# Attention units of the transformer block: score tiles brought forward, placed between the next projections, and the timing of the softmax reciprocals

A Trainium2 kernel in raw Bass, reviewed for correctness before it was run.

## The reference

~~~python
import numpy as np
import jax
import jax.numpy as jnp
def _softmax(x, axis=-1):
    return jax.nn.softmax(x, axis=axis)
def _gelu(x):
    return jax.nn.gelu(x, approximate=True)
def _silu(x):
    return jax.nn.silu(x)
def _sigmoid(x):
    return jax.nn.sigmoid(x)
def _layernorm(x, axis=-1, eps=1e-05):
    m = jnp.mean(x, axis=axis, keepdims=True)
    v = jnp.var(x, axis=axis, keepdims=True)
    return (x - m) / jnp.sqrt(v + eps)
def _scatter_add(tgt, idx, src, axis=0):
    return tgt.at[idx].add(src)
def _segment_sum(src, seg, n):
    return jax.ops.segment_sum(src, seg, n)
kernel_name = 'mk_hybrid_d1_jaxref_r4_43a904'
def setup_inputs(seed: int=0):
    np.random.seed(seed)
    _w = jnp.asarray
    def _L0_attn_a_setup():
        import jax, jax.numpy as jnp
        import numpy as np
        HIDDEN = 512
        NUM_HEADS = 16
        HEAD_DIM = HIDDEN // NUM_HEADS
        key = jax.random.key(seed)
        ks = jax.random.split(key, 5)
        B, S, H = (2, 512, HIDDEN)
        qkv_bound = float(np.sqrt(6.0 / (H + 3 * H)))
        out_bound = float(np.sqrt(6.0 / (H + H)))
        return {'x': jax.random.normal(ks[0], (B, S, H), dtype=jnp.float32), 'W_qkv': jax.random.uniform(ks[1], (3 * H, H), minval=-qkv_bound, maxval=qkv_bound, dtype=jnp.float32), 'b_qkv': jnp.zeros((3 * H,), dtype=jnp.float32), 'W_out': jax.random.uniform(ks[2], (H, H), minval=-out_bound, maxval=out_bound, dtype=jnp.float32), 'b_out': jnp.zeros((H,), dtype=jnp.float32)}
    _L0_attn_a_in = _L0_attn_a_setup()
    def _L0_attn_b_setup():
        import jax, jax.numpy as jnp
        import numpy as np
        B, T, C = (4, 512, 512)
        NUM_HEADS = 16
        HEAD_SIZE = C // NUM_HEADS
        key = jax.random.key(seed)
        ks = jax.random.split(key, 5)
        scale = 0.02
        return {'x': jax.random.normal(ks[0], (B, T, C), dtype=jnp.float32), 'w_qkv': jax.random.normal(ks[1], (C, 3 * NUM_HEADS * HEAD_SIZE), dtype=jnp.float32) * scale, 'b_qkv': jax.random.normal(ks[2], (3 * NUM_HEADS * HEAD_SIZE,), dtype=jnp.float32) * scale, 'w_proj': jax.random.normal(ks[3], (NUM_HEADS * HEAD_SIZE, C), dtype=jnp.float32) * scale, 'b_proj': jax.random.normal(ks[4], (C,), dtype=jnp.float32) * scale}
    _L0_attn_b_in = _L0_attn_b_setup()
    def _L0_ffn_setup():
        import jax, jax.numpy as jnp
        import numpy as np
        DIM_IN = 512
        DIM_HIDDEN = 2048
        key = jax.random.key(seed)
        k_x, k_g, k_u, k_d = jax.random.split(key, 4)
        s_in = 1.0 / np.sqrt(DIM_IN)
        s_hid = 1.0 / np.sqrt(DIM_HIDDEN)
        x = jax.random.normal(k_x, (4, 512, DIM_IN), dtype=jnp.float32)
        w_gate = jax.random.uniform(k_g, (DIM_HIDDEN, DIM_IN), jnp.float32, -s_in, s_in)
        w_up = jax.random.uniform(k_u, (DIM_HIDDEN, DIM_IN), jnp.float32, -s_in, s_in)
        w_down = jax.random.uniform(k_d, (DIM_IN, DIM_HIDDEN), jnp.float32, -s_hid, s_hid)
        return {'x': x, 'w_gate': w_gate, 'w_up': w_up, 'w_down': w_down}
    _L0_ffn_in = _L0_ffn_setup()
    _d = {'L0_attn_a_x': _L0_attn_a_in['x'], 'L0_attn_a_W_qkv': _L0_attn_a_in['W_qkv'], 'L0_attn_a_b_qkv': _L0_attn_a_in['b_qkv'], 'L0_attn_a_W_out': _L0_attn_a_in['W_out'], 'L0_attn_a_b_out': _L0_attn_a_in['b_out'], 'L0_attn_b_w_qkv': _L0_attn_b_in['w_qkv'], 'L0_attn_b_b_qkv': _L0_attn_b_in['b_qkv'], 'L0_attn_b_w_proj': _L0_attn_b_in['w_proj'], 'L0_attn_b_b_proj': _L0_attn_b_in['b_proj'], 'L0_ffn_w_gate': _L0_ffn_in['w_gate'], 'L0_ffn_w_up': _L0_ffn_in['w_up'], 'L0_ffn_w_down': _L0_ffn_in['w_down']}
    _x0 = _d['L0_attn_a_x']
    _d['L0_attn_a_x'] = jax.random.normal(jax.random.fold_in(jax.random.key(seed), 1), (2, 1024, 512), dtype=_x0.dtype)
    del _x0
    return _d
def reference(L0_attn_a_x, L0_attn_a_W_qkv, L0_attn_a_b_qkv, L0_attn_a_W_out, L0_attn_a_b_out, L0_attn_b_w_qkv, L0_attn_b_b_qkv, L0_attn_b_w_proj, L0_attn_b_b_proj, L0_ffn_w_gate, L0_ffn_w_up, L0_ffn_w_down):
    def _L0_attn_a_ref(x, W_qkv, b_qkv, W_out, b_out):
        import jax, jax.numpy as jnp
        import numpy as np
        HIDDEN = 512
        NUM_HEADS = 16
        HEAD_DIM = HIDDEN // NUM_HEADS
        B, S, H = x.shape
        qkv = x @ W_qkv.T + b_qkv
        q, k, v = jnp.split(qkv, 3, axis=-1)
        def to_heads(t):
            return t.reshape(B, S, NUM_HEADS, HEAD_DIM).transpose(0, 2, 1, 3)
        q, k, v = (to_heads(q), to_heads(k), to_heads(v))
        scale = HEAD_DIM ** (-0.5)
        scores = jnp.einsum('bnqd,bnkd->bnqk', q, k) * scale
        causal = jnp.triu(jnp.ones((S, S), dtype=bool), k=1)
        scores = jnp.where(causal, -jnp.inf, scores)
        attn = jax.nn.softmax(scores, axis=-1)
        out = jnp.einsum('bnqk,bnkd->bnqd', attn, v)
        out = out.transpose(0, 2, 1, 3).reshape(B, S, H)
        return out @ W_out.T + b_out
    def _L0_attn_b_ref(x, w_qkv, b_qkv, w_proj, b_proj):
        import jax, jax.numpy as jnp
        import numpy as np
        B, T, C = (4, 512, 512)
        NUM_HEADS = 16
        HEAD_SIZE = C // NUM_HEADS
        b, t, c = x.shape
        h, d = (NUM_HEADS, HEAD_SIZE)
        qkv = x @ w_qkv + b_qkv
        q, k, v = jnp.split(qkv, 3, axis=-1)
        q = q.reshape(b, t, h, d).transpose(0, 2, 1, 3)
        k = k.reshape(b, t, h, d).transpose(0, 2, 1, 3)
        v = v.reshape(b, t, h, d).transpose(0, 2, 1, 3)
        scores = jnp.einsum('bhqd,bhkd->bhqk', q, k) * d ** (-0.5)
        causal = jnp.tril(jnp.ones((t, t), dtype=bool))
        scores = jnp.where(causal, scores, jnp.float32(-jnp.inf))
        attn = jax.nn.softmax(scores, axis=-1)
        out = jnp.einsum('bhqk,bhkd->bhqd', attn, v)
        out = out.transpose(0, 2, 1, 3).reshape(b, t, h * d)
        return out @ w_proj + b_proj
    def _L0_ffn_ref(x, w_gate, w_up, w_down):
        import jax, jax.numpy as jnp
        import numpy as np
        DIM_IN = 512
        DIM_HIDDEN = 2048
        gate = jnp.einsum('bsd,hd->bsh', x, w_gate)
        up = jnp.einsum('bsd,hd->bsh', x, w_up)
        gated = jax.nn.silu(gate) * up
        return jnp.einsum('bsh,dh->bsd', gated, w_down)
    x = L0_attn_a_x
    x = x + _L0_attn_a_ref(_layernorm(x, axis=-1), L0_attn_a_W_qkv, L0_attn_a_b_qkv, L0_attn_a_W_out, L0_attn_a_b_out)
    x = x + _L0_ffn_ref(_layernorm(x, axis=-1), L0_ffn_w_gate, L0_ffn_w_up, L0_ffn_w_down)
    x = x + _L0_attn_b_ref(_layernorm(x, axis=-1), L0_attn_b_w_qkv, L0_attn_b_b_qkv, L0_attn_b_w_proj, L0_attn_b_b_proj)
    x = x + _L0_ffn_ref(_layernorm(x, axis=-1), L0_ffn_w_gate, L0_ffn_w_up, L0_ffn_w_down)
    return x
_drawn_inputs = setup_inputs
def setup_inputs(seed=0):
    import zlib
    import numpy as np
    out = dict(_drawn_inputs(seed))
    spreads = {'L0_attn_a_b_qkv': (0.0, 0.1), 'L0_attn_a_b_out': (0.0, 0.1)}
    factors = {'L0_attn_b_b_qkv': 6.516, 'L0_attn_b_b_proj': 2.991}
    for name, (base, spread) in spreads.items():
        noise = np.random.default_rng([zlib.crc32(name.encode()), seed]).standard_normal(out[name].shape)
        drawn = base * np.exp(spread * noise) if base else spread * noise
        out[name] = jnp.asarray(drawn.astype(out[name].dtype))
    for name, factor in factors.items():
        out[name] = (out[name] * factor).astype(out[name].dtype)
    return out
~~~

## The kernel before

This version passed the check below.

Parts that the change does not touch are left out, as marked.

~~~python
from contextlib import ExitStack
import concourse.bass as bass
from concourse import mybir
F32 = mybir.dt.float32
F32R = mybir.dt.float32r
BF16 = mybir.dt.bfloat16
ALU = mybir.AluOpType
ACT = mybir.ActivationFunctionType
P = 128
BATCH, TOKENS, DIM, HIDDEN, HEADS = 2, 1024, 512, 2048, 16
LAYERS = 2
HEAD = DIM // HEADS
SCALE = float(HEAD) ** -0.5
EPS = 1e-5
KT = DIM // P
TT = TOKENS // P
CHUNK = 512
CT = CHUNK // P
CHUNKS = TOKENS // CHUNK
GH = P // HEAD
GROUPS = HEADS // GH
UNITS = GROUPS * CHUNKS
BLOCK = 256
BT = BLOCK // P
BLOCKS = HIDDEN // BLOCK
STEPS = BLOCKS * CHUNKS
SLOT = 1024
V_SLOTS, QK_SLOT0, WO_SLOT0, FFN_SLOT0 = (0, 1), 2, 2 + GROUPS, 4 + GROUPS
SLOTS = FFN_SLOT0 + 3 * BLOCKS
SPLIT_BEFORE = {1: QK_SLOT0 + 2, 2: QK_SLOT0 + 3, 3: WO_SLOT0, 4: WO_SLOT0 + 1, 5: FFN_SLOT0, 7: FFN_SLOT0 + 1}
LOAD_BESIDE = {1: WO_SLOT0, 2: WO_SLOT0 + 1, 3: FFN_SLOT0, 4: FFN_SLOT0 + 1, 6: FFN_SLOT0 + 2}
PLACES = 5
LENT_PLACES = (0, 1)
ATTN_PLACES = (2, 4, 3, 3, 2, 4, 3, 2)
FFN_PLACES = (4, 1, 0, 3, 2)
AHEAD = QK_SLOT0 + 1
def place(i):
    return ATTN_PLACES[i] if i < FFN_SLOT0 else FFN_PLACES[(i - FFN_SLOT0) % PLACES]
def slot_before(i):
    return max((j for j in range(i) if place(j) == place(i)), default=None)
def unit(u):
    return u // CHUNKS, u % CHUNKS
def key_tiles(u):
    return CT * (unit(u)[1] + 1)
def downs_after(s):
    return {0: (0,), 1: (), STEPS - 2: (s - 1, s), STEPS - 1: (s,)}.get(s, (s - 1,))
EARLY = {1: 2, 3: 11, 5: 11, 7: 14}
def beside(u):
    if u == UNITS - 1:
        return [("op", t) for t in range(CT)] + [("ln2", 0), ("ln2", 1)]
    tiles = [("s1", u + 1, s) for s in range(GH * CT)][EARLY.get(u + 1, 0):]
    ahead = [("s1", u + 2, s) for s in range(EARLY.get(u + 2, 0))]
    return tiles + ahead[:1] + [("mt", u + 1)] + ahead[1:]
def points(u):
    if u == UNITS - 1:
        return [9, 11, 13, 15, 22, 25]
    n = len(beside(u)) - sum(BETWEEN.get(u, ()))
    first = FIRST[unit(u)[1]]
    return [first + i * (4 * (key_tiles(u) - 1) - TAIL - first) // n for i in range(n)]
SIDE_UNITS = (2, *range(3, UNITS, 2))
SIDE_ORDER = [("v", t) for t in range(CT, TT)] + [(w, u) for u in SIDE_UNITS for w in "qk"]
SIDE = {name: n for n, name in enumerate(SIDE_ORDER)}
SIDE_USES = len(SIDE)
def ring_order():
    yield from (("ln1", 0), ("ln1", 1), *(("v", t) for t in range(CT)))
    yield from (("q", 0), ("ln1", 2), ("k", 0), ("ln1", 3), ("q", 1), ("k", 1))
    for u in range(-1, UNITS):
        if 0 <= u < UNITS - 2 and u + 2 not in SIDE_UNITS:
            yield from (("q", u + 2), ("k", u + 2))
        yield from beside(u)
    yield ("gu", 0, 0)
    yield from (("op", t) for t in range(CT, TT))
    yield from (("gu", 0, 1), ("ln2", 2), ("ln2", 3))
    yield from (("gu", s, t) for s in range(1, STEPS) for t in range(BT))
TAKE_AFTER = (8, 17)
RECIPS = 8
AFTER_STORE = 2
BETWEEN = {0: (2, 1, 2, 1), 1: (2, 2, 2, 2), 3: (2, 2, 2, 2), 5: (2, 2, 2, 2)}
LO_BEFORE = {0: (2, 5), 1: (2, 6), 3: (2, 6), 5: (2, 6)}
RECIPS_BETWEEN = 6
FIRST = (0, 1)
TAIL = 1
RING = {name: n for n, name in enumerate(ring_order())}
RING_USES = len(RING)
assert RING_USES % 2 == 0 and SLOTS % 2 == 0
J_BASE = [sum(key_tiles(v) for v in range(u)) for u in range(UNITS)]
KEY_STEPS = sum(key_tiles(u) for u in range(UNITS))
S2_STEPS = GH * KEY_STEPS
ROWS = STEPS * CT
HID_TILES = STEPS * BT
K_BUFS, Q_BUFS = 4, 3
PLACE_AT = (0, *range(K_BUFS + Q_BUFS - 1, K_BUFS + Q_BUFS + PLACES - len(LENT_PLACES)))
STACKED = ((0, 2), (0, 3), (1, 2))
def block_kernel(nc, x_in, attn_w, ffn_w, qk_bias, row_bias, out):
    with ExitStack() as ctx:
        def sb(name, shape, dt=F32):
            return ctx.enter_context(nc.sbuf_tensor(name, shape, dt))
        def sem(name):
            return ctx.enter_context(nc.semaphore(name))
        x = sb("x", [P, TT, DIM])
        xt_hi = sb("xt_hi", [P, KT, TOKENS], F32R)
        xt_lo = sb("xt_lo", [P, KT, TOKENS], F32R)
        v = sb("v", [P, TT, DIM])
        attn = sb("attn", [P, GROUPS, TOKENS])
        area = sb("area", [P, K_BUFS + Q_BUFS + PLACES - len(LENT_PLACES), 2 * SLOT], F32R)
        kq_stack = area[:, 0:K_BUFS + Q_BUFS, :].rearrange("p b (h n) -> p b h n", h=GH)
        k_stack = kq_stack[:, 0:K_BUFS, :, :]
        q_stack = kq_stack[:, K_BUFS:, :, :]
        h_parts = q_stack[:, 0:2, :, :].rearrange("p b (s t) n -> p b s t n", s=2)
        prob = sb("prob", [P, 2, GH, CHUNK])
        silu = prob[:, 0, 0:2, :]
        hidden = prob[:, 1, 0:2, :]
        kq_parts = sb("kq_parts", [P, 4, CHUNK], F32R)
        mask_row = sb("mask_row", [P, TOKENS], BF16)
        xn = sb("xn", [P, 2, DIM])
        sum_out = xn[:, :, :].bitcast(BF16)
        w_stage = sb("w_stage", [P, 2, SLOT])
        table_out = sb("table_out", [1, 1])
        recip = sb("recip", [P, CHUNK])
        bias_rows = sb("bias_rows", [P, 2, DIM])
        bias_qk = sb("bias_qk", [P, 2, GROUPS])
        ident = sb("ident", [P, P])
        ones = sb("ones", [P, HEAD])
        row_max = sb("row_max", [P, 2, GH * CT])
        nm_hi = sb("nm_hi", [GH * CT, P], F32R)
        nm_lo = sb("nm_lo", [GH * CT, P], F32R)
        stats = sb("stats", [P, TT, 6])
        mean_var = sb("mean_var", [P, TT, 2])
        var_eps = sb("var_eps", [P, TT])
        rstd = sb("rstd", [P, TT])
        minus_half = sb("minus_half", [P, CT])
        ring = [ctx.enter_context(nc.psum_tensor(f"ring{i}", [P, 2, CHUNK], F32)) for i in range(2)]
        bank = [ctx.enter_context(nc.psum_tensor(f"bank{i}", [P, CHUNK], F32)) for i in range(4)]
        out_bank, den_bank = bank[2], bank[3]
        x_loaded = [sem(f"x_loaded{c}") for c in range(CHUNKS)]
        x_stored = [sem(f"x_stored{t}") for t in range(TT)]
        bias_loaded = sem("bias_loaded")
        w_loaded = [sem("w_loaded0"), sem("w_loaded1")]
        kq_stacked = [[sem(f"kq_stacked{n}_{h}") for h in range(GH)] for n in range(2)]
        max_stacked = [sem("max_stacked0"), sem("max_stacked1")]
        const_ready, w_split, w_hi_done = sem("const_ready"), sem("w_split"), sem("w_hi_done")
        rstd_ready, out_bias_added, mask_done = sem("rstd_ready"), sem("out_bias_added"), sem("mask_done")
        ones_ready, attn_hi_done, attn_split = sem("ones_ready"), sem("attn_hi_done"), sem("attn_split")
        ring_full, s2_full, pv_done, rows_full = sem("ring_full"), sem("s2_full"), sem("pv_done"), sem("rows_full")
        side_full = sem("side_full")
        xt_hi_ready, qk_hi_ready, prob_ready, silu_ready = (
            sem("xt_hi_ready"), sem("qk_hi_ready"), sem("prob_ready"), sem("silu_ready"))
        evacuated = sem("evacuated")
        ring_drained, stats_done, var_ready, xn_ready = (
            sem("ring_drained"), sem("stats_done"), sem("var_ready"), sem("xn_ready"))
        max_ready, nm_hi_done, max_split, recip_done = (
            sem("max_ready"), sem("nm_hi_done"), sem("max_split"), sem("recip_done"))
        side_taken = sem("side_taken")
        attn_ready, last_hi_done, last_split = sem("attn_ready"), sem("last_hi_done"), sem("last_split")
        h_hi_done, h_ready, rows_drained = sem("h_hi_done"), sem("h_ready"), sem("rows_drained")
        def projected(u, w):
            if u == 2:
                return bank[2 + w][:, :]
            if u in SIDE_UNITS:
                return ring[(RING["mt", u - 2] + w) % 2][:, 1, :]
            return buffer_of(("qk"[w], u))[:, 0, :]
        def side_done(it, name):
            return it * SIDE_USES + SIDE[name] + 1
        def wait_projected(wait, it, u, w):
            name = ("qk"[w], u)
            if name in SIDE:
                wait(side_full, side_done(it, name))
            else:
                wait(ring_full, full(it, name))
        RING_CREDIT = 2
        def parts_of(u):
            if u == 1:
                return attn[:, 2:4, :].rearrange("p g (s n) -> p (g s) n", n=CHUNK).bitcast(F32R)
            return kq_parts
        def k_buffer(u):
            return (u - 2) % K_BUFS
        def q_buffer(u):
            return u % Q_BUFS
        def xn_tile(t):
            return xn[:, t % 2, :] if t % 4 < 2 else attn[:, t % 2, 0:DIM]
        def buffer_of(name):
            return ring[RING[name] % 2]
        def full(it, name):
            return it * RING_USES + RING[name] + 1
        def drained(it, name):
            return it * RING_USES + RING[name] + 1 + RING_CREDIT
        def buffer_free(it, name):
            return it * RING_USES + RING[name] - 1 + RING_CREDIT
        def stacked(it, u, each):
            return 16 * each * (it * (UNITS // 2) + u // 2 + 1)
        def w_part(slot, cols):
            at = PLACE_AT[place(slot)]
            return area[:, at, cols], area[:, at, cols.start + SLOT:cols.stop + SLOT]
        CONSTS = 5
        def wait_alone(eng, semaphore, value):
            if not isinstance(value, int):
                value = eng.snap(eng.to_reg(value))
            eng.wait_ge(const_ready, CONSTS)
            eng.wait_ge(semaphore, value)
        block = ctx.enter_context(nc.Block())
        @block.sync
        def _(sp):
            def load_weights(i, it, attn_src):
                if i >= 2 or it is not None:
                    wait_alone(sp, w_split, (0 if it is None else it * SLOTS) + i - 1)
                j = i % SLOTS
                src = attn_src[j] if j < FFN_SLOT0 else ffn_w[j - FFN_SLOT0]
                sp.dma_start(w_stage[:, j % 2, :], src).then_inc(w_loaded[j % 2], 16)
            def load_biases(layer):
                sp.dma_start(bias_qk[:, :, :], qk_bias[layer]).then_inc(bias_loaded, 16)
                for r in range(2):
                    sp.dma_start(bias_rows[:, r, :], row_bias[layer, r:r + 1, :].to_broadcast([P, DIM])
                                 ).then_inc(bias_loaded, 16)
            def stack_qk(it, u):
                if u in SIDE_UNITS:
                    wait_alone(sp, side_taken, side_done(it, ("k", u)))
                else:
                    wait_alone(sp, ring_drained, drained(it, ("k", u)))
                kb, qb = k_buffer(u), K_BUFS + q_buffer(u)
# ... lines 220 to 240 left out
            with sp.Fori(0, BATCH) as b:
                with sp.Fori(0, LAYERS) as layer:
# ... lines 243 to 259 left out
                    for i in range(12, SLOTS + AHEAD):
                        load_weights(i, it, own if i < SLOTS else other)
                for c in range(CHUNKS):
                    for n in range(CT + AFTER_STORE):
# ... lines 264 to 278 left out
        def _(pool):
            def split_weights(it, i):
# ... lines 281 to 286 left out
                if before is not None:
# ... lines 288 to 290 left out
                    elif after in SIDE:
                        wait_alone(pool, side_full, side_done(it, after))
                    else:
                        wait_alone(pool, ring_full, full(it, after))
                elif place(j) in LENT_PLACES:
                    lent_steps = KEY_STEPS if place(j) == 0 else J_BASE[6]
                    wait_alone(pool, s2_full, it * S2_STEPS + GH * lent_steps)
                hi, lo, src = *w_part(j, slice(0, SLOT)), w_stage[:, j % 2, :]
# ... lines 299 to 301 left out
            def last_product(i):
# ... lines 303 to 309 left out
                x_last = b * CHUNKS + CHUNKS - 1
                return ("rows", x_last * CT + CT - 1) if part == 2 else ("gu", x_last, BT - 1)
            def inverse_deviation(it, ln, c):
                n = it * 2 * CHUNKS + ln * CHUNKS + c + 1
# ... lines 314 to 372 left out
        def _(act):
# ... lines 374 to 379 left out
            def iteration(it):
                def qk_to_hi(u, w):
                    g, _ = unit(u)
                    wait_projected(act.wait_ge, it, u, w)
                    if u >= 2 and w == 0:
                        before = u - 1 if u > 2 else 0
                        for h in range(GH):
                            act.wait_ge(kq_stacked[before % 2][h], stacked(it, before, len(STACKED)))
                    elif u == 0 and w == 0:
                        act.wait_ge(bias_loaded, it * 48 + 48)
# ... lines 390 to 422 left out
                for u in range(UNITS):
                    if u + 2 < UNITS:
# ... lines 425 to 428 left out
                        qk_to_hi(u + 2, 1)
                    else:
                        if u == UNITS - 1:
                            evacuate(u - 1)
# ... lines 433 to 461 left out
        def _(dve):
# ... lines 463 to 475 left out
            def chunk_stats(it, c, loads):
                dve.wait_ge(x_loaded[c], loads * (16 * CT))
                for t in range(c * CT, (c + 1) * CT):
                    tile_stats(t)
                chunk_variance(it, 0, c)
            def normalise_pair(it, ln, r):
                if r >= 2:
                    dve.wait_ge(ring_full, full(it, (f"ln{ln + 1}", r - 2)))
                dve.wait_ge(rstd_ready, it * 2 * CHUNKS + ln * CHUNKS + 2 * r // CT + 1)
                for t in (2 * r, 2 * r + 1):
                    dve.tensor_scalar(xn_tile(t), x[:, t, :], mean_var[:, t, 0:1], rstd[:, t:t + 1],
                                      ALU.subtract, ALU.mult).then_inc(xn_ready, 1)
            def xt_to_lo(it, ln, r):
                name = (f"ln{ln + 1}", r)
                dve.wait_ge(xt_hi_ready, it * TT + ln * (TT // 2) + r + 1)
                for t in range(2):
                    cols = slice((2 * r + t) * P, (2 * r + t + 1) * P)
                    src = buffer_of(name)[:, t, :].rearrange("p (k n) -> p k n", n=P)
                    ins = dve.tensor_tensor(xt_lo[:, :, cols], src, xt_hi[:, :, cols].bitcast(F32), ALU.subtract)
                ins.then_inc(ring_drained, 1)
            def iteration(it, b, layer):
                def take_v(t):
                    if t < CT:
                        dve.wait_ge(ring_full, full(it, ("v", t)))
                        src, taken = buffer_of(("v", t))[:, 0, :], ring_drained
                    else:
                        dve.wait_ge(side_full, side_done(it, ("v", t)))
                        src, taken = bank[t - CT][:, :], side_taken
                    dve.tensor_tensor(v[:, t, :], src, bias_rows[:, 0, :], ALU.add).then_inc(taken, 1)
                def qk_to_lo(u, w):
                    g, _ = unit(u)
                    part = 2 - 2 * w
                    dve.wait_ge(qk_hi_ready, it * 2 * UNITS + 2 * u + w + 1)
                    dve.scalar_tensor_tensor(parts_of(u)[:, part + 1, :], projected(u, w), bias_qk[:, w, g:g + 1],
                                             parts_of(u)[:, part, :].bitcast(F32), ALU.add, ALU.subtract
                                             ).then_inc(side_taken if u in SIDE_UNITS else ring_drained, 1)
                def maximum(u, s):
                    name = ("s1", u, s)
                    keys = (unit(u)[1] * CT + s % CT + 1) * P
                    src = buffer_of(name)[:, :, :].rearrange("p b n -> p (b n)")
                    wait_alone(dve, ring_full, full(it, name))
                    dve.tensor_tensor_reduce(
                        out=sum_out[:, RING[name] % 2, 0:keys], in0=src[:, 0:keys], in1=mask_row[:, TOKENS - keys:],
                        scale=1.0, scalar=-3.3e38, op0=ALU.add, op1=ALU.max,
                        accum_out=row_max[:, u % 2, s:s + 1]).then_inc(ring_drained, 1)
                def split_max(u):
                    dve.wait_ge(ring_full, full(it, ("mt", u)))
                    src = buffer_of(("mt", u))[0:GH * CT, 0, 0:P]
                    if u:
                        dve.wait_ge(max_stacked[(u - 1) % 2], stacked(it, u - 1, 2))
                    dve.tensor_scalar(nm_hi[:, :], src, -1.0, None, ALU.mult).then_inc(nm_hi_done, 1)
                    dve.wait_ge(nm_hi_done, it * UNITS + u + 1)
                    dve.scalar_tensor_tensor(nm_lo[:, :], src, -1.0, nm_hi[:, :].bitcast(F32), ALU.mult,
                                             ALU.subtract).then_inc(max_split, 1)
                    dve.wait_ge(max_split, it * UNITS + u + 1)
                    dve.tensor_copy(row_max[0:1, u % 2, 0:1], row_max[0:1, u % 2, 0:1]).then_inc(ring_drained, 1)
                def recip_part(u, n):
                    if n == 0:
                        dve.wait_ge(evacuated, it * UNITS + u + 1)
                    cols = slice(n * CHUNK // RECIPS, (n + 1) * CHUNK // RECIPS)
                    dve.reciprocal(recip[:, cols], recip[:, cols]).then_inc(recip_done, 1)
                def normalise_attn(u):
                    g, c = unit(u)
                    cols = slice(c * CHUNK, (c + 1) * CHUNK)
                    dve.wait_ge(recip_done, (it * UNITS + u + 1) * RECIPS)
                    dve.tensor_tensor(attn[:, g, cols], attn[:, g, cols], recip[:, :], ALU.mult).then_inc(attn_ready, 1)
                def split_last():
                    g, c = unit(UNITS - 1)
                    cols = slice(c * CHUNK, (c + 1) * CHUNK)
                    dve.wait_ge(attn_ready, it * UNITS + UNITS)
                    dve.tensor_copy(xt_hi[:, g, cols], attn[:, g, cols]).then_inc(last_hi_done, 1)
                    dve.wait_ge(last_hi_done, it + 1)
                    dve.tensor_tensor(xt_lo[:, g, cols], attn[:, g, cols], xt_hi[:, g, cols].bitcast(F32),
                                      ALU.subtract).then_inc(last_split, 1)
                def add_projected(t):
                    name = ("op", t)
                    dve.wait_ge(ring_full, full(it, name))
                    if t == 0:
                        dve.wait_ge(out_bias_added, it * TT + TT)
                    dve.tensor_tensor(x[:, t, :], x[:, t, :], buffer_of(name)[:, 0, :], ALU.add).then_inc(ring_drained, 1)
                    dve.wait_ge(ring_drained, drained(it, name))
                    tile_stats(t)
                def add_rows(row, t, b):
                    dve.wait_ge(rows_full, it * ROWS + row + 1)
                    dve.tensor_tensor(x[:, t, :], x[:, t, :], bank[b][:, :], ALU.add).then_inc(rows_drained, 1)
                def hidden_parts(s, t):
                    n = s * BT + t
                    dve.wait_ge(silu_ready, it * HID_TILES + n + 1)
                    if n >= 2:
                        dve.wait_ge(h_ready, it * HID_TILES + n - 1)
                    dve.tensor_tensor(hidden[:, n % 2, :], silu[:, n % 2, :], buffer_of(("gu", s, t))[:, 1, :], ALU.mult
                                      ).then_inc(ring_drained, 1)
                    dve.wait_ge(ring_drained, drained(it, ("gu", s, t)))
                    hi = h_parts[:, s % 2, 0, t, :]
                    dve.tensor_copy(hi, hidden[:, n % 2, :]).then_inc(h_hi_done, 1)
                    dve.wait_ge(h_hi_done, it * HID_TILES + n + 1)
                    dve.tensor_tensor(h_parts[:, s % 2, 1, t, :], hidden[:, n % 2, :], hi.bitcast(F32), ALU.subtract
                                      ).then_inc(h_ready, 1)
                def down_rows(s):
                    for t in range(CT):
                        add_rows(s * CT + t, s % CHUNKS * CT + t, t)
                chunk_stats(it, 1, b + 1)
                dve.wait_ge(bias_loaded, it * 48 + 48)
                take_v(0)
                normalise_pair(it, 0, 2)
                normalise_pair(it, 0, 3)
                for t in range(1, CT):
                    take_v(t)
                qk_to_lo(0, 0)
                xt_to_lo(it, 0, 2)
                qk_to_lo(0, 1)
                xt_to_lo(it, 0, 3)
                take_v(CT)
                qk_to_lo(1, 0)
                qk_to_lo(1, 1)
                take_v(CT + 1)
                take = {"s1": maximum, "mt": split_max}
                for u in range(-1, UNITS - 1):
                    parts = list(range(RECIPS)) if u > 0 else []
                    def some_recips(count):
                        for n in parts[:count]:
                            recip_part(u - 1, n)
                            if n == RECIPS - 1:
                                normalise_attn(u - 1)
                        del parts[:count]
                    if 0 <= u < UNITS - 2 and u not in LO_BEFORE:
                        qk_to_lo(u + 2, 0)
                        some_recips(RECIPS_BETWEEN)
                        qk_to_lo(u + 2, 1)
                    for n, (what, *which) in enumerate(beside(u)):
                        if n in LO_BEFORE.get(u, ()):
                            qk_to_lo(u + 2, LO_BEFORE[u].index(n))
                        take[what](*which)
                        if u < 0 and n in TAKE_AFTER:
                            take_v(CT + 2 + TAKE_AFTER.index(n))
                        some_recips(1 if n < len(beside(u)) - 1 else RECIPS)
                for n in range(RECIPS):
                    recip_part(UNITS - 2, n)
                normalise_attn(UNITS - 2)
                for t in range(CT):
                    add_projected(t)
                chunk_variance(it, 1, 0)
                normalise_pair(it, 1, 0)
                normalise_pair(it, 1, 1)
                xt_to_lo(it, 1, 0)
                xt_to_lo(it, 1, 1)
                for n in range(RECIPS):
                    recip_part(UNITS - 1, n)
                normalise_attn(UNITS - 1)
                split_last()
                hidden_parts(0, 0)
                for t in range(CT, TT):
                    add_projected(t)
                chunk_variance(it, 1, 1)
                normalise_pair(it, 1, 2)
                normalise_pair(it, 1, 3)
                hidden_parts(0, 1)
                xt_to_lo(it, 1, 2)
                xt_to_lo(it, 1, 3)
                down_rows(0)
                for s in range(1, STEPS - 1):
                    for t in range(BT):
                        hidden_parts(s, t)
                    for d in downs_after(s):
                        down_rows(d)
                dve.wait_ge(rows_drained, it * ROWS + ROWS - CT)
                chunk_stats(it + 1, 0, b + layer + 1)
                normalise_pair(it + 1, 0, 0)
                normalise_pair(it + 1, 0, 1)
                hidden_parts(STEPS - 1, 0)
                hidden_parts(STEPS - 1, 1)
                xt_to_lo(it + 1, 0, 0)
                xt_to_lo(it + 1, 0, 1)
                down_rows(STEPS - 1)
                dve.wait_ge(rows_drained, it * ROWS + ROWS)
            chunk_stats(0, 0, 1)
            normalise_pair(0, 0, 0)
            normalise_pair(0, 0, 1)
            xt_to_lo(0, 0, 0)
            xt_to_lo(0, 0, 1)
            with dve.Fori(0, BATCH) as b:
                with dve.Fori(0, LAYERS) as layer:
                    iteration(b * LAYERS + layer, b, layer)
        @block.tensor
        def _(pe):
            pe.wait_ge(const_ready, CONSTS)
            pe.wait_ge(ring_drained, RING_CREDIT)
            def transpose_pair(it, ln, r):
                name = (f"ln{ln + 1}", r)
                pe.wait_ge(ring_drained, buffer_free(it, name))
                pe.wait_ge(xn_ready, it * 2 * TT + ln * TT + 2 * r + 2)
                for t in range(2):
                    for k in range(KT):
                        cols = slice(k * P, (k + 1) * P)
                        ins = pe.transpose(buffer_of(name)[:, t, cols], xn_tile(2 * r + t)[:, cols], ident[:, :])
                ins.then_inc(ring_full, 1)
            def iteration(it):
                def three(dst, terms, first=True, last=True):
                    n = len(terms)
                    for k, (ah, al, bh, bl) in enumerate(terms):
                        pe.matmul(dst, ah, bh, start=first and k == 0, stop=False)
                        pe.matmul(dst, ah, bl, start=False, stop=False)
                        ins = pe.matmul(dst, al, bh, start=False, stop=last and k == n - 1)
                    return ins
                BUT_LAST, LAST_GROUP = range(GROUPS - 1), range(GROUPS - 1, GROUPS)
                def xt_part(k, cols):
                    return xt_hi[:, k, cols], xt_lo[:, k, cols]
                def value_part(t, k):
                    if k == 0:
                        if t < CT:
                            pe.wait_ge(ring_drained, buffer_free(it, ("v", t)))
                        pe.wait_ge(ring_drained, drained(it, ("ln1", t // 2)))
                        pe.wait_ge(w_split, it * SLOTS + V_SLOTS[1] + 1)
                    dst = buffer_of(("v", t))[:, 0, :] if t < CT else bank[t - CT][:, :]
                    terms = [(*xt_part(k, slice(t * P, (t + 1) * P)),
                              *w_part(V_SLOTS[k // 2], slice(k % 2 * DIM, (k % 2 + 1) * DIM)))]
                    ins = three(dst, terms, k == 0, k == KT - 1)
                    if k == KT - 1:
                        ins.then_inc(ring_full if t < CT else side_full, 1)
                def value_tile(t):
                    for k in range(KT):
                        value_part(t, k)
                def project(u, w, half):
                    g, c = unit(u)
                    if half == 0:
                        if u == 2:
                            pe.wait_ge(side_taken, side_done(it, ("v", TT - 2 + w)))
                        elif u in SIDE_UNITS:
                            pe.wait_ge(ring_drained, drained(it, ("s1", u - 2, GH * CT - 2 + w)))
                        else:
                            pe.wait_ge(ring_drained, buffer_free(it, ("qk"[w], u)))
                        if w == 0:
                            pe.wait_ge(ring_drained, drained(it, ("ln1", 2 * c + 1)))
                            pe.wait_ge(w_split, it * SLOTS + QK_SLOT0 + g + 1)
                    cols = slice(c * CHUNK, (c + 1) * CHUNK)
                    terms = [(*w_part(QK_SLOT0 + g, slice((2 * k + w) * P, (2 * k + w + 1) * P)), *xt_part(k, cols))
                             for k in range(half * KT // 2, (half + 1) * KT // 2)]
                    ins = three(projected(u, w), terms, half == 0, half == 1)
                    if half == 1:
                        ins.then_inc(side_full if u in SIDE_UNITS else ring_full, 1)
                def keys_of(u, chunk):
                    return k_buffer(u - unit(u)[1] + chunk)
                def scores(u, s):
                    _, c = unit(u)
                    h, t = divmod(s, CT)
                    if t == 0:
                        pe.wait_ge(kq_stacked[u % 2][h], stacked(it, u, len(STACKED)))
                    pe.wait_ge(ring_drained, buffer_free(it, ("s1", u, s)))
                    q = q_stack[0:3 * HEAD, q_buffer(u), h, t * P:(t + 1) * P]
                    for kc in range(c + 1):
                        n = CHUNK if kc < c else (t + 1) * P
                        ins = pe.matmul(buffer_of(("s1", u, s))[:, kc, 0:n], q,
                                        k_stack[0:3 * HEAD, keys_of(u, kc), h, 0:n], start=True, stop=True)
                    ins.then_inc(ring_full, 1)
                def transpose_max(u):
                    pe.wait_ge(ring_drained, buffer_free(it, ("mt", u)))
                    pe.wait_ge(ring_drained, drained(it, ("s1", u, GH * CT - 1)))
                    pe.transpose(buffer_of(("mt", u))[0:GH * CT, 0, 0:P], row_max[:, u % 2, :], ident[:, :]
                                 ).then_inc(ring_full, 1)
                def scores_t(u, j, h):
                    _, c = unit(u)
                    n = GH * (J_BASE[u] + j) + h
                    off = max(0, j - CT * c) * P
                    if u == 0 and j == 0 and h == 0:
                        pe.wait_ge(side_taken, side_done(it, ("v", TT - 1)))
                    if j == 0 and h == 0:
                        pe.wait_ge(max_stacked[u % 2], stacked(it, u, 2))
                        if u == 2:
                            pe.wait_ge(ones_ready, it + 1)
                    if n >= 2:
                        pe.wait_ge(prob_ready, it * S2_STEPS + n - 1)
# ... lines 747 to 749 left out
                def weigh(u, j, what):
# ... lines 751 to 762 left out
                    for h in range(GH):
                        rows = slice(h * HEAD, (h + 1) * HEAD)
                        dst, a = ((out_bank, v[:, j, g * P + h * HEAD:g * P + (h + 1) * HEAD]) if what == "values"
                                  else (den_bank, ones[:, :]))
                        ins = pe.matmul(dst[rows, off:], a, prob[:, step % 2, h, off:], start=j == 0,
                                        stop=j == key_tiles(u) - 1, tile_position=(0, h * HEAD))
# ... lines 769 to 828 left out
                run = {"s1": scores, "mt": transpose_max,
                       "op": lambda t: project_out(t, range(GROUPS) if t >= 2 else LAST_GROUP),
                       "ln2": lambda r: transpose_pair(it, 1, r)}
                for n, (what, *which) in enumerate(beside(-1)):
                    run[what](*which)
                    if n % 2 and n // 2 < 2 * KT:
                        value_part(CT + 2 + n // 2 // KT, n // 2 % KT)
                for u in range(UNITS):
# ... lines 837 to 841 left out
                    def between(quarter):
                        nonlocal early
                        if u in BETWEEN:
                            for what, *which in beside(u)[early:early + BETWEEN[u][quarter]]:
                                run[what](*which)
                            early += BETWEEN[u][quarter]
                    if u + 2 < UNITS:
                        project(u + 2, 0, 0)
# ... lines 850 to 860 left out
                        between(3)
                    else:
                        if u == UNITS - 1:
                            project_out(0, BUT_LAST)
# ... lines 865 to 873 left out
                    for j in range(1, key_tiles(u)):
                        for half, what in enumerate(("values", "sums")):
                            for own in range(2):
                                if own == 0:
                                    scores_t(u, j, 2 * half)
                                    scores_t(u, j, 2 * half + 1)
                                else:
                                    weigh(u, j - 1, what)
                                for (name, *which), at in zip(beside(u)[early:], points(u)):
                                    if at == point:
                                        run[name](*which)
# ... lines 885 to 930 left out
def kernel(**inputs):
# ... lines 932 to 936 left out
    args = [nc.dram_tensor(n, a.shape, mybir.dt.from_np(a.dtype), kind="ExternalInput").ap() for n, a in laid.items()]
    out = nc.dram_tensor("out", (BATCH, TOKENS, DIM), F32, kind="ExternalOutput").ap()
# ... lines 939 to 942 left out
~~~

## The change

The change reshapes how each attention unit overlaps the next units' work. Units 3 and 5 get twelve score tiles early instead of eleven, and the tiles placed between the four projection quarters drop from eight to six, in the pattern unit 0 already uses. VectorE's low-part splits move to match. The reciprocals of the previous unit's softmax sums now start at the seventh side item, so VectorE serves the ring and the splits first and does not stop early for the evacuation.

~~~diff
--- before.py
+++ after.py
@@ -43,9 +43,9 @@
 def key_tiles(u):
     return CT * (unit(u)[1] + 1)
 def downs_after(s):
     return {0: (0,), 1: (), STEPS - 2: (s - 1, s), STEPS - 1: (s,)}.get(s, (s - 1,))
-EARLY = {1: 2, 3: 11, 5: 11, 7: 14}
+EARLY = {1: 2, 3: 12, 5: 12, 7: 14}
 def beside(u):
     if u == UNITS - 1:
         return [("op", t) for t in range(CT)] + [("ln2", 0), ("ln2", 1)]
     tiles = [("s1", u + 1, s) for s in range(GH * CT)][EARLY.get(u + 1, 0):]
@@ -74,10 +74,11 @@
     yield from (("gu", s, t) for s in range(1, STEPS) for t in range(BT))
 TAKE_AFTER = (8, 17)
 RECIPS = 8
 AFTER_STORE = 2
-BETWEEN = {0: (2, 1, 2, 1), 1: (2, 2, 2, 2), 3: (2, 2, 2, 2), 5: (2, 2, 2, 2)}
-LO_BEFORE = {0: (2, 5), 1: (2, 6), 3: (2, 6), 5: (2, 6)}
+BETWEEN = {0: (2, 1, 2, 1), 1: (2, 1, 2, 1), 3: (2, 1, 2, 1), 5: (2, 1, 2, 1)}
+LO_BEFORE = {0: (2, 5), 1: (2, 5), 3: (2, 5), 5: (2, 5)}
+RECIPS_FROM = 6
 RECIPS_BETWEEN = 6
 FIRST = (0, 1)
 TAIL = 1
 RING = {name: n for n, name in enumerate(ring_order())}
@@ -607,9 +608,10 @@
                             qk_to_lo(u + 2, LO_BEFORE[u].index(n))
                         take[what](*which)
                         if u < 0 and n in TAKE_AFTER:
                             take_v(CT + 2 + TAKE_AFTER.index(n))
-                        some_recips(1 if n < len(beside(u)) - 1 else RECIPS)
+                        if n >= RECIPS_FROM:
+                            some_recips(1 if n < len(beside(u)) - 1 else RECIPS)
                 for n in range(RECIPS):
                     recip_part(UNITS - 2, n)
                 normalise_attn(UNITS - 2)
                 for t in range(CT):
~~~

## The check

The check is the build for the chip, then a run in the instruction-level simulator with its race detector on. The run must end, and the outputs must be finite and agree with the reference within bounds. The ways it can end:

A. it passes
B. a data race: two accesses to the same memory (SBUF, PSUM or DRAM) that nothing orders, a PSUM bank conflict among them
C. a semaphore race: a wait that different increments can meet, or an increment or clear that is not ordered with a wait and can change what the wait sees
D. deadlock or hang: instructions wait on each other for ever, whether the build finds the cycle, the simulator stops, or the run times out
E. NaN or inf turns up in an output or on the way
F. wrong values: finite, but they differ from the reference by more than the check allows
G. a read of memory that was never written or still holds another tile's data, or an access out of bounds
H. the build refuses the kernel: no space, an operand or instruction that the hardware rules do not allow, or a check of the builder such as low-precision accumulation
I. the chip stops the program with an error

## The review, before the run

**Ring sequence.** `EARLY` only moves one tile from `beside(2)` to `beside(1)` and one from `beside(4)` to `beside(3)`. `beside(1)` and `beside(3)` now have 29 items, and `beside(2)` and `beside(4)` have 5. `RING_USES` is unchanged, and PE and DVE both walk `beside(u)`, so `ring_full` and `ring_drained` keep one order. Safe.

**Points.** For u=1 and u=3, n = 29 - 6 = 23, with points 1 + i*26//23, the last 25. For u=5, n = 25 and the last is 25. For u=2 and u=4, n = 5 gives 0, 2, 4, 6, 8. All are distinct and inside the 28 or 12 points available. Safe.

**Projection in the ring's second banks.** `projected` follows the parity of `("mt", u - 2)`. `project` waits for `("s1", u - 2, GH * CT - 2 + w)`, which sits two ring uses earlier in the same buffer. This does not depend on absolute parity. Even units' scores touch only bank 0. Early tiles of units 3 and 5 write bank 1 only after `kq_stacked`, which follows `side_taken`, which follows `qk_hi_ready`. Safe.

**`BETWEEN` against `LO_BEFORE`.** With (2,1,2,1) and (2,5), PE should have issued items 0-1 before finishing w=0, and items 0-4 before finishing w=1. DVE drains exactly those first. This is unit 0's existing pattern, so no new cycle with two ring buffers is apparent. Part of the PE sequence is not shown.

**`row_max`, `sum_out`, `q_stack`.** Twelve early tiles are three whole heads. Unit 7 already brings fourteen forward. Unit 3 uses `row_max` half 1, whose previous reader, `mt` 1, has finished. Safe.

**Reciprocals: the least trusted place.** `parts` is rebuilt for each u, and only `some_recips` empties it. The flush is the `else RECIPS` branch at the last item. That branch now sits under `if n >= RECIPS_FROM:` with `RECIPS_FROM = 6`. It therefore runs only if `beside(u)` has at least seven items:

- u=1, 3: 29 items. Eight reciprocals and one `normalise_attn` are issued.
- u=5: 31 items. Complete.
- u=2, 4: 5 items, n = 0..4. `RECIPS_BETWEEN` issues 6 parts. The last two, and `normalise_attn(1)` or `normalise_attn(3)`, are never emitted.
- u=6: 3 items, and the `u < UNITS - 2` branch is skipped. No part of unit 5 is emitted, nor is `normalise_attn(5)`.

No later code picks these up. The loop after the units handles `UNITS - 2` only.

Counts in the first iteration: unit 0 gives 8, unit 1 gives 6, unit 2 gives 8, so `recip_done` can reach 22. At u=3 the eighth part falls at n=13, and `normalise_attn(2)` then runs `dve.wait_ge(recip_done, (it * UNITS + u + 1) * RECIPS)`, which is 24. DVE is in order and is the only visible incrementer, so it would wait for ever. The ring then stops draining, and PE, ACT and the DMA waits behind it stop too.

ACT may stop sooner. `evacuate(2)` reuses the single `recip` buffer and must be held until unit 1's normalisation. Its body is not shown, but a wait there on `attn_ready` 2 or `recip_done` 16 cannot be met, since those stand at 1 and 14. DVE would then stall on `qk_hi_ready` or `evacuated`. The result is the same.

**Alternatives.** Unnormalised `attn` columns or partly inverted `recip` would give wrong values, but the run cannot reach an output. A race on `recip` would come first only if `evacuate` had no guard against its previous reader, which the earlier passing version makes unlikely. Nothing touches shapes, dtypes, allocation or operand rules.

A 2%, B 2%, C 1%, D 92%, E 0.5%, F 1.5%, G 0.5%, H 0.4%, I 0.1%.

Forecast: D

## The result

The version deadlocked.

~~~text
DeadlockException: Deadlock detected!
simulate(): machine quiescent with 11 timeline(s) still parked — deadlock:
  core 0 I-2088: parked on SemWait { wait: SyncWait { sync_type: semaphore, id: 151, ant_name: Some("attn_ready"), wait_mode: sem_ge_reg, wait_value: None, wait_reg: Some("Activation_tmp_2085") }, receive_overhead_ns: 8 }
  core 0 I-2089: parked on DeviceAcquire { device: Engine { engine: Activation, component: WAIT_STAGE }, role: OTHER, parts: DeviceParts { mask: 65535, mode: 0 } }
  core 0 I-2091: parked on DeviceAcquire { device: Engine { engine: Activation, component: WAIT_STAGE }, role: OTHER, parts: DeviceParts { mask: 65535, mode: 0 } }
  core 0 I-275: parked on SemWait { wait: SyncWait { sync_type: semaphore, id: 150, ant_name: Some("side_taken"), wait_mode: sem_ge_reg, wait_value: None, wait_reg: Some("SP_SP_tmp_269_snap_271") }, receive_overhead_ns: 0 }
  core 0 I-3678: parked on SemWait { wait: SyncWait { sync_type: semaphore, id: 138, ant_name: Some("qk_hi_ready"), wait_mode: sem_ge_reg, wait_value: None, wait_reg: Some("DVE_tmp_3675") }, receive_overhead_ns: 7 }
  core 0 I-6233: parked on DeviceAcquire { device: Engine { engine: PE, component: WAIT_STAGE }, role: OTHER, parts: DeviceParts { mask: 65535, mode: 0 } }
  core 0 I-6233: parked on SemWait { wait: SyncWait { sync_type: semaphore, id: 142, ant_name: Some("ring_drained"), wait_mode: sem_ge_reg, wait_value: None, wait_reg: Some("PE_tmp_6230") }, receive_overhead_ns: 29 }
  core 0 I-6235: parked on DeviceAcquire { device: Engine { engine: PE, component: WAIT_STAGE }, role: OTHER, parts: DeviceParts { mask: 65535, mode: 0 } }
  core 0 I-9330: parked on DeviceAcquire { device: Engine { engine: Pool, component: WAIT_STAGE }, role: OTHER, parts: DeviceParts { mask: 65535, mode: 0 } }
  core 0 I-9476: parked on DeviceAcquire { device: Engine { engine: DVE, component: WAIT_STAGE }, role: OTHER, parts: DeviceParts { mask: 65535, mode: 0 } }
  core 0 I-962: parked on SemWait { wait: SyncWait { sync_type: semaphore, id: 139, ant_name: Some("prob_ready"), wait_mode: sem_ge_reg, wait_value: None, wait_reg: Some("Pool_Pool_tmp_956_snap_958") }, receive_overhead_ns: 35 }
  Core 0: DVE waits for ACT, ACT waits for DVE.
  The program has branches, so an instruction said to be still to come may never run.
  Core 0: DVE is stuck at I-3678 (TensorScalarPtr, kernel.py:510): qk_hi_ready (Sem138) is 10 and must be >= 11. ACT I-1702 (Activation, kernel.py:391) adds 1 on each pass of its loop, and ACT is stuck in that loop at I-2088; 15 more instructions would add to it.
[cut]
~~~

## The repair

A later version passed the same check. Against the failing version:

~~~diff
--- before.py
+++ after.py
@@ -603,20 +603,22 @@
                         qk_to_lo(u + 2, 0)
                         some_recips(RECIPS_BETWEEN)
                         qk_to_lo(u + 2, 1)
                     for n, (what, *which) in enumerate(beside(u)):
                         if n in LO_BEFORE.get(u, ()):
                             qk_to_lo(u + 2, LO_BEFORE[u].index(n))
                         take[what](*which)
                         if u < 0 and n in TAKE_AFTER:
                             take_v(CT + 2 + TAKE_AFTER.index(n))
-                        if n >= RECIPS_FROM:
-                            some_recips(1 if n < len(beside(u)) - 1 else RECIPS)
+                        if n == len(beside(u)) - 1:
+                            some_recips(RECIPS)
+                        elif n >= RECIPS_FROM:
+                            some_recips(1)
                 for n in range(RECIPS):
                     recip_part(UNITS - 2, n)
                 normalise_attn(UNITS - 2)
                 for t in range(CT):
                     add_projected(t)
                 chunk_variance(it, 1, 0)
                 normalise_pair(it, 1, 0)
                 normalise_pair(it, 1, 1)
                 xt_to_lo(it, 1, 0)
~~~

## Why

**The lines.** `for n, (what, *which) in enumerate(beside(u)):` used to call `some_recips(1 if n < len(beside(u)) - 1 else RECIPS)` for every item. The `else RECIPS` arm was the flush. It issued what was left in `parts`, and with the eighth part it issued `normalise_attn(u - 1)`. The change put both arms under `if n >= RECIPS_FROM:`, with `RECIPS_FROM = 6`. A unit with fewer than seven side items therefore never flushes, and `parts` is rebuilt for the next u.

**The item counts.**
- `beside(2)` and `beside(4)` have 16 - 12 tiles plus one `mt`, which is 5 items.
- `beside(6)` has 16 - 14 tiles plus one `mt`, which is 3 items.
- `beside(1)` and `beside(3)` have 29 items, and `beside(5)` has 31, so these still finish.

At u=2 `some_recips(RECIPS_BETWEEN)` issues six of unit 1's parts. The last two parts and `normalise_attn(1)` are never emitted.

**The trip.** DVE needs `qk_hi_ready` at 11 and finds 10. The threshold is `it * 2 * UNITS + 2 * u + w + 1`, where the last three terms run from 1 to 16. So 11 means it=0, projected unit 5, w=0. That is `qk_to_lo(5, 0)`, which `LO_BEFORE[3]` places at n=2 of `beside(3)`.

By then DVE has issued 8 + 6 = 14 reciprocals and one `normalise_attn`, for unit 0. By the code `attn_ready` stands at 1.

**Code order.** On DVE, `normalise_attn(1)` should stand at the last item of u=2, ahead of `qk_to_lo(5, 0)`, but it is missing. The next add to `attn_ready` is `normalise_attn(2)`, at n=13 of u=3, behind `qk_to_lo(5, 0)`.

On ACT, the parked wait on `attn_ready` stands before the activation that would raise `qk_hi_ready` to 11. So ACT waits for an add that DVE lacks at that point, and DVE waits for ACT. This is the tool's "DVE waits for ACT, ACT waits for DVE."

If DVE could pass, it would still stop at `normalise_attn(2)` at the latest. There `(it * UNITS + u + 1) * RECIPS` is 24, while 8 + 6 + 8 gives 22.

The parked PE wait on `ring_drained` and SP wait on `side_taken` are on semaphores that DVE increments. They fit as consequences, but their thresholds are not printed.

**The repair.** `if n == len(beside(u)) - 1: some_recips(RECIPS)` makes the flush depend only on the item being the last. `elif n >= RECIPS_FROM: some_recips(1)` keeps the delayed start for single parts.
- At u=2 and u=4 the flush at n=4 issues the two missing parts and the normalisation.
- At u=6 it issues all eight at n=2, with the normalisation.
- For u=1, 3 and 5 nothing changes, since `parts` is already empty at the last item.

Each unit again gives eight increments of `recip_done` and one of `attn_ready`. This restores missing work and silences nothing, and the later version passed.

**Unrelated lines.** The new `EARLY`, `BETWEEN` and `LO_BEFORE` values and `RECIPS_FROM` itself are untouched by the repair, and the passing version keeps them. The old `EARLY` of 11 would give `beside(2)` six items, n up to 5, so the guarded flush would also have missed it (not run).

**Not settled.** The register value ACT waits for is not printed. A wait for 2, guarding `recip` in `evacuate`, fits the numbers, but that body is left out.

## On a chip

It would hang on a chip too: the missing increments are absent from the instruction stream and the next add to `attn_ready` stands behind DVE's own wait on ACT, so the waits can never be met, which the Trainium skill's "Debugging Trainium Hangs" lists as an unsatisfiable set of semaphore waits. This rests on the code, the tool message and that page; no chip run is shown.

## The review in hindsight

The forecast was right, and so was the cause. The deciding step was to ask when the guarded branch runs at all: "It therefore runs only if `beside(u)` has at least seven items". Setting that against the item count of every u gave 5, 5 and 3 for u=2, 4 and 6. Reading on past the loop then showed that no later code makes up the missing work, and the counts of `recip_done` and `attn_ready` showed waits that could not be met.

One weak point is the order of the two stopping points. The review put the wait for 24 at n=13 of u=3 first, and offered the ACT stall as something that "may" come sooner. The run stopped at the second.

The printed `LO_BEFORE` already showed that `qk_to_lo(5, 0)` comes at n=2 of the same loop, eleven items before the eighth reciprocal. Any ACT wait on the missing normalisation ahead of that activation would therefore catch DVE first. The review did name `attn_ready` 2 against 1, and `qk_hi_ready` as a place where DVE would stall. The body that holds the ACT wait is left out, so leaving its place open was fair.

## What to carry to other kernels

When a guard is put around a call that both paces work and flushes the remainder on the last trip, check the shortest trip count against the guard: the flush must not depend on the threshold. Count every variant of the loop, because here 29 and 31 items worked while 5 and 3 dropped work. Then total the semaphore increments per unit against the next wait, since one dropped increment also leaves the running count one short at every later wait.
